# A change to a kernel

A Trainium2 kernel in Tile for eight cores. Each change is traced through the code before it is run; then its result is given, and at the end why.

## The inputs

From the reference program:

~~~python
kernel_name = 'mk_conv_attn_hybrid_d2_conv_nhwc256_8cb289'
~~~

The reference program's inputs, by name, type and shape, before any split over the cores:

~~~text
x: bfloat16 [8, 32, 32, 256]
L0_conv_conv_w: bfloat16 [3, 3, 256, 192]
L0_conv_conv_b: bfloat16 [192]
L0_conv_qkv_w: bfloat16 [256, 192]
L0_conv_qkv_b: bfloat16 [192]
L0_conv_attn_w: bfloat16 [64, 64]
L0_conv_attn_b: bfloat16 [64]
L0_conv_key_rel_w: bfloat16 [63, 8]
L0_conv_key_rel_h: bfloat16 [63, 8]
L1_attn_W_q: bfloat16 [256, 128]
L1_attn_W_k: bfloat16 [256, 128]
L1_attn_W_v: bfloat16 [256, 128]
L1_attn_W_o: bfloat16 [128, 256]
L1_attn_b_o: bfloat16 [256]
L1_ffn_Wr: bfloat16 [256, 8]
L1_ffn_br: bfloat16 [8]
L1_ffn_W1: bfloat16 [8, 256, 512]
L1_ffn_b1: bfloat16 [8, 512]
L1_ffn_W2: bfloat16 [8, 512, 256]
L1_ffn_b2: bfloat16 [8, 256]
L1_ffn_gamma: bfloat16 [256]
L1_ffn_beta: bfloat16 [256]
~~~

## The kernel

This version passes the check below. Parts that the changes do not touch are left out, as marked.

~~~python
import contextlib
import math
import numpy as np
import ml_dtypes
import concourse.bass as bass
from concourse import mybir
from concourse.replica_groups import (
    PhysicalAddress,
    get_dma_mask_from_physical,
    logical_to_physical_core_id,
)
F = mybir.ActivationFunctionType
A = mybir.AluOpType
X = mybir.AxisListType.X
f32 = mybir.dt.float32
bf16 = mybir.dt.bfloat16
u32 = mybir.dt.uint32
BF = ml_dtypes.bfloat16
def input_shard_spec():
    return {"x": (("core_a", "core_b", "hbm"), None, None, None)}
def _consts():
    p = np.arange(128)
    ident = np.eye(128, dtype=np.float32)
    gmat = (p[:, None] // 8 == p[None, :] // 8).astype(np.float32) / 8.0
    rmask = (p[:, None] % 8 == np.arange(8)[None, :]).astype(np.float32)
    vmask = (p[:, None] // 8 == np.arange(8)[None, :]).astype(np.float32)
    kqscale = np.where(p < 64, 1.0, 8.0 ** -0.5).astype(np.float32)[:, None]
    cf = np.concatenate([gmat, rmask, vmask, kqscale], axis=1).astype(np.float32)
    sta = np.zeros((128, 512), np.float32)
    for t in range(2):
        for jl in range(4):
            for q in range(128):
                col = jl * 128 + q
                sta[64 * t + 8 + q // 4, col] = 1.0
                sta[64 * t + 40 + 4 * (q % 4) + jl, col] = 1.0
    return ident, cf, sta
def kernel(tc, ins, outs):
    nc = tc.nc
    id_np, cf_np, sta_np = _consts()
    id_d = nc.inline_tensor(id_np.astype(BF), name="id_tab")
    cf_d = nc.inline_tensor(cf_np, name="cf_tab")
    sta_d = nc.inline_tensor(sta_np.astype(BF), name="sta_tab")
    E = mybir.EngineType
# ... lines 44 to 54 left out
    ):
        S3 = [128, 1536]
        def ps_s(shape, dt=f32):
            return pp.tile(shape, dt, tag="S", name="psS")
        def ps_a(shape, dt=f32):
            return pp.tile(shape, dt, tag="aux", name="psA")
        outer.enter_context(tc.manual_schedule(engines={E.PE, E.Activation, E.DVE}))
        inner.enter_context(tc.manual_schedule(engines={E.Pool, E.SP}))
        x_sb = wp.tile([128, 8, 256], bf16, name="x_sb", tag="xn2")
# ... lines 64 to 66 left out
        ident = cp.tile([128, 128], bf16, name="ident")
# ... lines 68 to 71 left out
        relw = cp.tile([63, 2, 8], bf16, name="relw")
        nc.sync.dma_start(out=relw[:, 0, :], in_=ins["L0_conv_key_rel_w"][:, :])
        nc.sync.dma_start(out=relw[:, 1, :], in_=ins["L0_conv_key_rel_h"][:, :])
        cf = cp.tile([128, cf_np.shape[1]], f32, name="cf")
        nc.sync.dma_start(out=cf[:], in_=cf_d[:, :])
        qkvw = cp.tile([128, 2, 192], bf16, name="qkvw")
        nc.scalar.dma_start(
            out=qkvw[:], in_=ins["L0_conv_qkv_w"][:, :].rearrange("(t c) o -> c t o", t=2)
        )
        colb = cp.tile([128, 2], bf16, name="colb")
        nc.gpsimd.dma_start(
            out=colb[0:64, 0:1], in_=ins["L0_conv_qkv_b"][0:64].rearrange("(h d o) -> d h o", d=8, o=1)
        )
        nc.gpsimd.dma_start(
            out=colb[64:128, 0:1], in_=ins["L0_conv_qkv_b"][64:128].rearrange("(h d o) -> d h o", d=8, o=1)
        )
        nc.gpsimd.dma_start(
            out=colb[0:64, 1:2], in_=ins["L0_conv_qkv_b"][128:192].rearrange("(p o) -> p o", o=1)
        )
        stc = cp.tile([128, 512], bf16, name="stc")
        nc.sync.dma_start(out=stc[:], in_=sta_d[:, :])
        attw = cp.tile([64, 64], bf16, name="attw")
        nc.sync.dma_start(out=attw[:], in_=ins["L0_conv_attn_w"][:, :])
        rowb = cp.tile([128, 4, 256], bf16, name="rowb")
        nc.sync.dma_start(
            out=rowb[:, 0, 0:192], in_=ins["L0_conv_conv_b"][:].unsqueeze(0).to_broadcast([128, 192])
        )
        nc.sync.dma_start(
            out=rowb[:, 0, 192:256], in_=ins["L0_conv_attn_b"][:].unsqueeze(0).to_broadcast([128, 64])
        )
        convw = cp.tile([128, 2, 9, 192], bf16, name="convw")
        for t in range(2):
            nc.sync.dma_start(
                out=convw[:, t, :, :],
                in_=ins["L0_conv_conv_w"][:, :, :, :].rearrange("a b (t c) o -> t c (a b) o", t=2)[t],
            )
        wq = cp.tile([128, 2, 128], bf16, name="wq")
        wk = cp.tile([128, 2, 128], bf16, name="wk")
        wv = cp.tile([128, 2, 128], bf16, name="wv")
        wo = cp.tile([128, 256], bf16, name="wo")
        wr = cp.tile([128, 2, 8], bf16, name="wr")
        br = cp.tile([1, 8], bf16, name="br")
        w1a = cp.tile([128, 8, 2, 512], bf16, name="w1a")
        w2a = cp.tile([128, 8, 4, 256], bf16, name="w2a")
        b1a = cp.tile([128, 8, 4], bf16, name="b1a")
        b1r = cp.tile([32, 128], bf16, name="b1r")
        b2a = cp.tile([1, 8, 256], bf16, name="b2a")
        def late_loads():
            for t_, nm in ((wv, "L1_attn_W_v"), (wq, "L1_attn_W_q"), (wk, "L1_attn_W_k")):
                nc.sync.dma_start(out=t_[:], in_=ins[nm][:, :].rearrange("(t c) o -> c t o", t=2))
            nc.sync.dma_start(out=wo[:], in_=ins["L1_attn_W_o"][:, :])
            nc.sync.dma_start(out=b1r[:], in_=ins["L1_ffn_b1"][:, :].rearrange("e (t f) -> (e t) f", t=4))
# ... lines 124 to 128 left out
            for e in range(0, 8, 4):
# ... lines 130 to 132 left out
                )
                nc.sync.dma_start(
                    out=w2a[:, e:e + 4, :, :],
                    in_=ins["L1_ffn_W2"][e:e + 4, :, :].rearrange("e (t c) f -> c e t f", t=4),
                )
        gmat = cf[:, 0:128]
        rmask = cf[:, 128:136]
        vmask = cf[:, 136:144]
        kqscale = cf[:, 144:145]
        xT = wp.tile([128, 2, 1024], bf16, name="xT", tag="xTn1")
        xp = wp.tile([128, 2, 10, 136], bf16, name="xp")
        sta = wp.tile([128, 8, 512], bf16, name="sta", tag="ev0")
        mov = wp.tile([128, 8, 1024], bf16, name="mov", tag="big")
        rel = wp.tile([128, 2, 2, 1024], bf16, name="rel", tag="ev1")
        t1 = wp.tile([128, 8, 256], f32, name="t1", tag="ev2")
        va = wp.tile([128, 8, 8, 65], bf16, name="va", tag="ev3")
        kq = wp.tile([128, 1024], bf16, name="kq")
        vT = wp.tile([64, 1024], bf16, name="vT")
        th = cp.tile([128, 63, 8], bf16, name="th")
        tx = cp.tile([128, 2, 32, 8], bf16, name="tx")
        qkvp = cp.tile([128, 2, 2, 8, 8], bf16, name="qkvp")
        bd = cp.tile([64, 8, 64], bf16, name="bd")
        epsc = cp.tile([128, 1], f32, name="epsc")
        mhalf = cp.tile([128, 4], f32, name="mhalf")
        epsr = cp.tile([128, 4], f32, name="epsr")
        colf = cp.tile([128, 3], f32, name="colf")
        relrep = wp.tile([63, 2, 2, 8, 8], bf16, name="relrep")
# ... lines 160 to 162 left out
        for ct in range(2):
            nc.gpsimd.memset(xp[:, ct, 1:9, 0:4], 0.0)
            nc.gpsimd.memset(xp[:, ct, 1:9, 132:136], 0.0)
            nc.gpsimd.memset(xp[:, ct, 0:10:9, :], 0.0)
        for k in range(2):
            for w in range(2):
                nc.gpsimd.tensor_copy(
                    relrep[:, k, w, :, :], relw[:, k, :].unsqueeze(2).to_broadcast([63, 8, 8])
                )
        for ct in range(2):
            for w in range(2):
                nc.gpsimd.tensor_copy(
                    qkvp[:, ct, w, :, :],
                    qkvw[:, ct, 64 * w:64 * w + 64].rearrange("p (h d) -> p d h", d=8),
                )
        nc.gpsimd.tensor_copy(colf[:, 0:1], colb[:, 0:1])
        nc.gpsimd.tensor_copy(colf[0:64, 1:2], colb[0:64, 1:2])
        nc.gpsimd.tensor_tensor(colf[:, 2:3], colf[:, 0:1], kqscale, op=A.mult)
        nc.gpsimd.memset(va[:, :, :, 64:65], 1.0)
        nc.gpsimd.tensor_copy(sta[:, 0, :], stc[:])
        nc.gpsimd.tensor_tensor(
            bd[:], attw[:].unsqueeze(1).to_broadcast([64, 8, 64]),
            vmask[0:64, :].unsqueeze(2).to_broadcast([64, 8, 64]), op=A.mult,
        )
        for h in range(1, 8):
            nc.gpsimd.tensor_copy(sta[:, h, :], stc[:])
        st6 = wp.tile([128, 2, 6], f32, name="st6")
        mv = wp.tile([128, 2], f32, name="mv")
        m2 = wp.tile([128, 2, 2], f32, name="m2")
        sums = wp.tile([128, 2], f32, name="sums")
        junk = wp.tile([128, 1024], bf16, name="junk")
        xps = [ps_a([128, 1024], bf16) for _ in range(2)]
        for kh in range(2):
            for ct in range(2):
                for k in range(4 * kh, 4 * kh + 4):
                    nc.tensor.transpose(
                        xps[ct][:, k * 128:(k + 1) * 128], x_sb[:, k, ct * 128:(ct + 1) * 128], ident[:]
                    )
        nc.scalar.activation(xT[:, 1, :], xps[1][:], F.Copy, accum_out=sums[:, 0:1])
        nc.scalar.activation(junk[:], xps[1][:], F.Square, scale=1.0 / 32.0, accum_out=m2[:, 1, 1:2])
        nc.vector.tensor_copy(xT[:, 0, :], xps[0][:])
        for hh in range(2):
            nc.vector.bn_stats(st6[:, hh, :], xT[:, 0, hh * 512:(hh + 1) * 512])
        nc.vector.bn_aggr(mv[:], st6[:])
        nc.vector.tensor_copy(m2[:, 0, 0:1], mv[:, 0:1])
        nc.vector.scalar_tensor_tensor(
            m2[:, 1, 0:1], mv[:, 0:1], mv[:, 0:1], mv[:, 1:2], op0=A.mult, op1=A.add
        )
        nc.vector.tensor_scalar(m2[:, 0, 1:2], sums[:, 0:1], 1.0 / 1024.0, None, op0=A.mult)
        twps = []
        for k in range(2):
            ps = ps_s([128, 63])
            nc.tensor.matmul(
                ps[:], relrep[:, k, :, :, :].rearrange("p w a b -> p (w a b)"), ident[0:63, 0:63], start=True, stop=True
            )
            twps.append(ps)
        gps = ps_a([128, 2, 2])
        nc.tensor.matmul(gps[:], gmat, m2[:], start=True, stop=True)
        gm = wp.tile([128, 2, 2], f32, name="gm")
        nc.vector.tensor_copy(gm[:], gps[:])
        gv = wp.tile([128, 3, 2], f32, name="gv")
        nc.vector.tensor_tensor(gv[:, 0, :], gm[:, 0, :], gm[:, 0, :], op=A.mult)
        nc.vector.tensor_tensor(gv[:, 1, :], gm[:, 1, :], gv[:, 0, :], op=A.subtract)
        nc.vector.tensor_scalar(gv[:, 1, :], gv[:, 1, :], 0.0, None, op0=A.max)
        nc.scalar.activation(gv[:, 2, :], gv[:, 1, :], F.Ln, bias=epsc[:, 0:1])
        ga = wp.tile([128, 2, 2], f32, name="ga")
        nc.scalar.activation(ga[:, 0, :], gv[:, 2, :], F.Exp, scale=-0.5)
        nc.vector.tensor_tensor(
            th[64:128, :, :], twps[1][64:128, :].unsqueeze(2).to_broadcast([64, 63, 8]),
            rmask[64:128, :].unsqueeze(1).to_broadcast([64, 63, 8]), op=A.mult,
        )
        for par in range(2):
            n = 32 - par
            nc.vector.tensor_tensor(
                tx[64:128, par, 0:n, :], twps[0][64:128, par:63:2].unsqueeze(2).to_broadcast([64, n, 8]),
                rmask[64:128, :].unsqueeze(1).to_broadcast([64, n, 8]), op=A.mult,
            )
        nc.vector.scalar_tensor_tensor(ga[:, 1, :], gm[:, 0, :], -1.0, ga[:, 0, :], op0=A.mult, op1=A.mult)
        for ct in range(2):
            nc.vector.tensor_scalar(
                xp[:, ct, 1:9, 4:132], xT[:, ct, :].rearrange("p (k r) -> p k r", k=8),
                ga[:, 0, ct:ct + 1], ga[:, 1, ct:ct + 1], op0=A.mult, op1=A.add,
            )
        for ct in range(2):
            x4 = xp[:, ct, :, :].rearrange("p s (y q) -> p s y q", q=4)
            nc.gpsimd.tensor_copy(x4[:, 0, 1:33, 1:4], x4[:, 8, 1:33, 0:3])
            nc.gpsimd.tensor_copy(x4[:, 9, 1:33, 0:3], x4[:, 1, 1:33, 1:4])
        nc.gpsimd.tensor_tensor(
            t1[:], x_sb[:], rowb[:, 0:1, :].to_broadcast([128, 8, 256]), op=A.add
        )
        ps = ps_s([128, 1024])
        for ct in range(2):
            for hh in range(2):
                nc.tensor.matmul(
                    ps[:, hh * 512:(hh + 1) * 512], qkvp[:, ct, :, :, :].rearrange("p w d h -> p (w d h)"), xp[:, ct, 1 + 4 * hh:5 + 4 * hh, 4:132],
                    start=ct == 0, stop=ct == 1,
                )
        nc.vector.tensor_scalar(
            kq[:, 0:512], ps[:, 0:512], colf[:, 0:1], kqscale, op0=A.add, op1=A.mult
        )
        nc.scalar.activation(
            kq[:, 512:1024], ps[:, 512:1024], F.Identity, bias=colf[:, 2:3], scale=kqscale
        )
        def rel_mm(half, kind, u, ps):
            qv = kq[64:128, :].rearrange("p (k y q) -> p k y q", k=8, q=4)[:, 4 * half:4 * half + 4]
            for i in range(32 if kind == 1 else 16):
                if kind == 1:
                    m = 31 - i + 16 * u
                    nc.tensor.matmul(
                        ps[:, i * 16:(i + 1) * 16],
                        th[64:128, m:m + 16, :].rearrange("p m h -> p (m h)"), qv[:, :, i, :],
                        start=True, stop=True,
                    )
                else:
                    k, q = i // 4, i % 4
                    m = 31 - (8 * q + 4 * half + k) + u
                    nc.tensor.matmul(
                        ps[:, i * 32:(i + 1) * 32],
                        tx[64:128, m % 2, m // 2:m // 2 + 16, :].rearrange("p m h -> p (m h)"),
                        qv[:, k, :, q], start=True, stop=True,
                    )
        def rel_evac(half, kind, u, ps, eng):
            r_ = rel[:, kind, u, half * 512:(half + 1) * 512].rearrange("p (k y q) -> p k y q", k=4, q=4)
            if kind == 1:
                o, i = r_.rearrange("p k y q -> p y k q"), ps.rearrange("p (y k q) -> p y k q", k=4, q=4)
            else:
                o, i = r_.rearrange("p k y q -> p k q y"), ps.rearrange("p (k q y) -> p k q y", k=4, q=4)
            if eng == "v":
                nc.vector.tensor_copy(o, i)
            else:
                nc.scalar.copy(o, i)
        def q_dma(eng, t):
            eng.dma_start(out=mov[64 * t:64 * t + 8, :, :], in_=kq[64:128, :])
        def k_dma(eng, t):
            eng.dma_start(
                out=sta[64 * t:64 * t + 8, :, :].rearrange("p h (j q) -> p h j q", j=4),
                in_=kq[0:64, :].rearrange("p (j t q) -> p t j q", t=2, q=128)[:, t],
            )
        def rel_dma(eng, half, kind, u, t):
            r0 = 64 * t + (8 + 16 * u if kind == 1 else 40)
            eng.dma_start(
                out=mov[r0:r0 + 16, :, half * 512:(half + 1) * 512],
                in_=rel[:, kind, u, half * 512:(half + 1) * 512],
            )
        for t in range(2):
            q_dma(nc.sync, t)
            k_dma(nc.sync, t)
        psh = ps_s([128, 2, 512])
        psw = ps_s([128, 2, 512])
        for u in range(2):
            rel_mm(0, 1, u, psh[:, u, :])
# ... lines 314 to 318 left out
        rel_evac(0, 0, 1, psw[:, 1, :], "s")
        rel_dma(nc.sync, 0, 1, 0, 0)
        rel_dma(nc.sync, 0, 1, 0, 1)
        rel_dma(nc.scalar, 0, 1, 1, 0)
        rel_dma(nc.scalar, 0, 1, 1, 1)
        rel_dma(nc.sync, 0, 0, 0, 0)
        rel_dma(nc.scalar, 0, 0, 1, 1)
        def vt_task(hh):
            ps = ps_a([64, 512])
            for ct in range(2):
                nc.tensor.matmul(
                    ps[:], qkvw[:, ct, 128:192], xp[:, ct, 1 + 4 * hh:5 + 4 * hh, 4:132],
                    start=ct == 0, stop=ct == 1,
                )
            nc.vector.tensor_scalar(vT[:, hh * 512:(hh + 1) * 512], ps[:], colf[0:64, 1:2], None, op0=A.add)
        def va_task(jt):
            ps = ps_a([128, 8, 64])
            nc.tensor.matmul(ps[:], vT[:, jt * 128:(jt + 1) * 128], bd[:], start=True, stop=True)
            nc.vector.tensor_copy(va[:, jt, :, 0:64], ps[:])
        def rel1_task(kind, u):
            ps = ps_a([128, 512])
            rel_mm(1, kind, u, ps[:])
            rel_evac(1, kind, u, ps[:], "v")
            for t in range(2):
                if kind == 1 or t == u:
                    rel_dma(nc.sync, 1, kind, u, t)
        def conv_piece(k, part, st):
            if part == 0:
                st["ps"] = ps_a([128, 192])
            ps = st["ps"]
            for n in range(part * 6, part * 6 + 6):
                tap, ct = n // 2, n % 2
                dy, dx = tap // 3, tap % 3
                nc.tensor.matmul(
                    ps[:], xp[:, ct, k + dx, 4 * dy:4 * dy + 128], convw[:, ct, tap, :],
                    start=n == 0, stop=n == 17,
                )
            if part == 2:
                nc.vector.tensor_tensor(t1[:, k, 0:192], ps[:], t1[:, k, 0:192], op=A.add)
        wvT = cp.tile([128, 256], bf16, name="wvT")
        wvo = cp.tile([128, 2, 256], bf16, name="wvo")
        def wvo_task(i):
            if i == 0:
                ps = ps_a([128, 256], bf16)
                for ct in range(2):
                    nc.tensor.transpose(ps[:, ct * 128:(ct + 1) * 128], wv[:, ct, :], ident[:])
                nc.vector.tensor_copy(wvT[:], ps[:])
            elif i < 3:
                ps = ps_a([128, 256])
                nc.tensor.matmul(ps[:], wvT[:, (i - 1) * 128:i * 128], wo[:], start=True, stop=True)
                nc.vector.tensor_copy(wvo[:, i - 1, :], ps[:])
            else:
                ps = ps_a([128, 32], bf16)
                nc.tensor.transpose(ps[:], b1r[:], ident[0:32, 0:32])
                nc.vector.tensor_copy(b1a[:].rearrange("p e t -> p (e t)"), ps[:])
        n1 = wp.tile([128, 8, 256], bf16, name="n1", tag="xTn1")
        n1T = wp.tile([128, 2, 1024], bf16, name="n1T", tag="n1Tw1")
        qT = wp.tile([128, 1024], bf16, name="qT")
        kT = wp.tile([128, 1024], bf16, name="kT")
        v2 = wp.tile([128, 8, 257], bf16, name="v2")
        nc.gpsimd.memset(v2[:, :, 256:257], 1.0)
        onec = cp.tile([128, 1], bf16, name="onec")
        nc.gpsimd.memset(onec[:], 1.0)
        onesr = cp.tile([1, 128], f32, name="onesr")
        nc.gpsimd.memset(onesr[:], 1.0)
        onesb = cp.tile([1, 128], bf16, name="onesb")
        nc.gpsimd.memset(onesb[:], 1.0)
        t2 = wp.tile([128, 8, 256], f32, name="t2")
        n2 = wp.tile([128, 8, 256], bf16, name="n2", tag="xn2")
        n2T = wp.tile([128, 2, 1024], bf16, name="n2T")
        def layernorm(src, ks, dst, on_act):
            n = len(ks)
            s6 = rp.tile([128, 4, 6], f32, tag="s6", name="s6")
            mvl = rp.tile([128, 4, 2], f32, tag="mvl", name="mvl")
            rst = rp.tile([128, 4, 2], f32, tag="rst", name="rst")
            for i, k in enumerate(ks):
                nc.vector.bn_stats(s6[:, i, :], src[:, k, :])
                nc.vector.bn_aggr(mvl[:, i, :], s6[:, i, :])
            if on_act:
                nc.scalar.activation(rst[:, 0:n, 0:1], mvl[:, 0:n, 1:2], F.Ln, bias=epsc[:, 0:1])
                nc.scalar.activation(rst[:, 0:n, 1:2], rst[:, 0:n, 0:1], F.Exp, scale=-0.5)
            else:
                nc.gpsimd.tensor_tensor(rst[:, 0:n, 0], mvl[:, 0:n, 1], epsr[:, 0:n], op=A.add)
                nc.gpsimd.tensor_tensor(rst[:, 0:n, 1], rst[:, 0:n, 0], mhalf[:, 0:n], op=A.pow)
            for i, k in enumerate(ks):
                nc.vector.tensor_scalar(
                    dst[:, k, :], src[:, k, :], mvl[:, i, 0:1], rst[:, i, 1:2], op0=A.subtract, op1=A.mult,
                )
        def transpose_ct(src, half, ct, dst, eng):
            ps = ps_a([128, 512], bf16)
            for kl in range(4):
                nc.tensor.transpose(
                    ps[:, kl * 128:(kl + 1) * 128], src[:, half * 4 + kl, ct * 128:(ct + 1) * 128], ident[:]
                )
            if eng == "v":
                nc.vector.tensor_copy(dst[:, ct, half * 512:(half + 1) * 512], ps[:])
            else:
                nc.scalar.copy(dst[:, ct, half * 512:(half + 1) * 512], ps[:])
        def proj_task(half, which, eng):
            w_, d_ = ((wk, kT), (wq, qT))[which]
            sl = slice(half * 512, half * 512 + 512)
            ps = ps_a([128, 512])
            for ct in range(2):
                nc.tensor.matmul(ps[:], w_[:, ct, :], n1T[:, ct, sl], start=ct == 0, stop=ct == 1)
            if eng == "v":
                nc.vector.tensor_copy(d_[:, sl], ps[:])
            else:
                nc.scalar.copy(d_[:, sl], ps[:])
        def v2_task(k):
            ps = ps_a([128, 256])
            for ct in range(2):
                nc.tensor.matmul(
                    ps[:], n1T[:, ct, k * 128:(k + 1) * 128], wvo[:, ct, :], start=ct == 0, stop=ct == 1
                )
            nc.vector.tensor_copy(v2[:, k, 0:256], ps[:])
        def base_task(half):
            sl = slice(half * 4, half * 4 + 4)
            nc.gpsimd.tensor_tensor(t1[:, sl, :], t1[:, sl, :], n1[:, sl, :], op=A.add)
            nc.gpsimd.tensor_tensor(
                t1[:, sl, :], t1[:, sl, :], rowb[:, 1:2, :].to_broadcast([128, 4, 256]), op=A.add
            )
        res = {}
        def pv0_task(h, half):
            ps = ps_a([128, 4, 65])
            for kl in range(4):
                for jt in range(8):
                    nc.tensor.matmul(
                        ps[:, kl, :], res[(0, half, h, jt)][:, kl * 128:(kl + 1) * 128], va[:, jt, h, :],
                        start=jt == 0, stop=jt == 7,
                    )
            rec = rp.tile([128, 4, 1], f32, tag="rec", name="rec")
            nc.vector.reciprocal(rec[:], ps[:, :, 64:65])
            for i in range(4):
                k = half * 4 + i
                nc.vector.scalar_tensor_tensor(
                    t1[:, k, 192:256], ps[:, i, 0:64], rec[:, i, :], t1[:, k, 192:256], op0=A.mult, op1=A.add
                )
        def pv1_piece(k):
            half, kl = k // 4, k % 4
            ps = ps_a([128, 257])
            for jt in range(8):
                nc.tensor.matmul(
                    ps[:], res[(1, half, 0, jt)][:, kl * 128:(kl + 1) * 128], v2[:, jt, :],
                    start=jt == 0, stop=jt == 7,
                )
            rec = rp.tile([128, 1], f32, tag="rec1", name="rec1")
            nc.vector.reciprocal(rec[:], ps[:, 256:257])
            nc.vector.scalar_tensor_tensor(
                t2[:, k, :], ps[:, 0:256], rec[:], t1[:, k, :], op0=A.mult, op1=A.add
            )
        urgent, lazy = [], []
        now = [0]
        def push(q, cost, f, *a, delay=0):
            q.append((now[0] + delay, cost, lambda: f(*a)))
        for hh in range(2):
            push(urgent, 440, vt_task, hh)
        for jt in range(8):
            push(urgent, 220, va_task, jt)
        def conv(k):
            st = {}
            for part in range(3):
                push(lazy, 480, conv_piece, k, part, st)
        conv(0)
        for kind in range(2):
            for u in range(2):
                push(lazy, 800 if kind else 400, rel1_task, kind, u)
        push(lazy, 1, late_loads)
        for k in range(1, 4):
            conv(k)
        push(lazy, 1, lambda: marks.add("conv0"))
        for i in range(4):
            push(lazy, 150, wvo_task, i)
        for k in range(4, 8):
            conv(k)
        marks = set()
        def take():
            for q in (urgent, lazy):
                for n, (w0, c, f) in enumerate(q):
                    if w0 <= now[0]:
                        del q[n]
                        return c, f
            return None
        def run_fill(budget):
            while budget > 0:
                nx = take()
                if nx is None:
                    break
                nx[1]()
                budget -= nx[0]
        def flush(q):
            while q:
                q.pop(0)[2]()
        def after_unit(u):
            layer, half, h, jt = u
            if jt != 7:
                return
            if layer == 0:
                push(urgent, 920, pv0_task, h, half)
                if half == 0 and h == 7:
                    while "conv0" not in marks:
                        lazy.pop(0)[2]()
                    def ln0():
                        layernorm(t1, range(4), n1, False)
                        base_task(0)
                    push(urgent, 1, ln0)
                    for ct in range(2):
                        push(lazy0, 250, transpose_ct, n1, 0, ct, n1T, "v", delay=5)
                    push(lazy0, 440, proj_task, 0, 0, "v", delay=6)
                    push(lazy0, 440, proj_task, 0, 1, "v", delay=7)
                    for k in range(4):
                        push(lazy0, 220, v2_task, k, delay=8)
                    lazy[0:0] = lazy0
            elif half == 0:
                for k in range(4):
                    push(urgent, 900, pv1_piece, k)
                def ln2a():
                    layernorm(t2, range(4), n2, False)
                push(urgent, 1, ln2a)
                for ct in range(2):
                    push(urgent, 250, transpose_ct, n2, 0, ct, n2T, "v", delay=5)
        lazy0 = []
        def logits(u, ps):
            layer, half, h, jt = u
            if layer == 0:
                t, jl = jt % 2, jt // 2
                nc.tensor.matmul(
                    ps, sta[64 * t:64 * t + 56, h, jl * 128:(jl + 1) * 128],
                    mov[64 * t:64 * t + 56, h, half * 512:(half + 1) * 512], start=True, stop=True,
                )
            else:
                nc.tensor.matmul(
                    ps, kT[:, jt * 128:(jt + 1) * 128], qT[:, half * 512:(half + 1) * 512], start=True, stop=True
                )
        u0 = [(0, half, h, jt) for half in range(2) for h in range(8) for jt in range(8)]
        u1 = [(1, 0, 0, jt) for jt in range(4)]
        u2 = [(1, 0, 0, jt) for jt in range(4, 8)] + [(1, 1, 0, jt) for jt in range(8)]
        def group(us):
            return [us[i:i + 3] for i in range(0, len(us), 3)]
        def emit_logits(grp):
            ps = ps_s(S3)
            for j, u in enumerate(grp):
                logits(u, ps[:, j * 512:(j + 1) * 512])
            return ps
        def emit_exp(grp, ps):
            pt = ptp.tile(S3, bf16, tag="pt", name="pt")
            n = 512 * len(grp)
            nc.scalar.activation(
                pt[:, 0:n], ps[:, 0:n], F.Exp, scale=1.0 if grp[0][0] == 0 else 128.0 ** -0.5
            )
            for j, u in enumerate(grp):
                res[u] = pt[:, j * 512:(j + 1) * 512]
        def run(groups, budget):
            pss = [emit_logits(g) for g in groups[:2]]
            for w, g in enumerate(groups):
                now[0] += 1
                emit_exp(g, pss[w])
                run_fill(budget)
                for u in g:
                    after_unit(u)
                if w + 2 < len(groups):
                    pss.append(emit_logits(groups[w + 2]))
        run(group(u0) + group(u1), 780)
        flush(urgent)
        flush(lazy)
        layernorm(t1, range(4, 8), n1, True)
        base_task(1)
        transpose_ct(n1, 1, 0, n1T, "v")
        transpose_ct(n1, 1, 1, n1T, "s")
        proj_task(1, 0, "v")
        proj_task(1, 1, "s")
        for k in range(4, 8):
            push(urgent, 220, v2_task, k)
        run(group(u2), 900)
        flush(urgent)
        for k in range(4, 8):
            pv1_piece(k)
        layernorm(t2, range(4, 8), n2, True)
        inner.close()
        mcf = wp.tile([128, 2], f32, name="mcf")
        ps = ps_a([128, 2])
        for ct in range(2):
# ... lines 600 to 604 left out
        wrf = cp.tile([128, 2, 8], f32, name="wrf")
        nc.vector.tensor_copy(wrf[:], wr[:])
        ps = ps_a([1, 8])
        for ct in range(2):
            nc.tensor.matmul(ps[:], mcf[:, ct:ct + 1], wrf[:, ct, :], start=ct == 0, stop=ct == 1)
        lg = wp.tile([1, 8], f32, name="lg")
        nc.vector.tensor_tensor(lg[:], ps[:], br[:], op=A.add)
        def softmax8(src, dst, nm):
            mx = wp.tile([1, 1], f32, name="mx" + nm)
            ss = wp.tile([1, 2], f32, name="ss" + nm)
            ex = wp.tile([1, 8], f32, name="ex" + nm)
            nc.vector.tensor_reduce(mx[:], src, axis=X, op=A.max, negate=True)
            nc.scalar.activation(ex[:], src, F.Exp, bias=mx[:], accum_out=ss[:, 0:1])
            nc.vector.reciprocal(ss[:, 1:2], ss[:, 0:1])
            nc.vector.tensor_scalar(dst, ex[:], ss[:, 1:2], None, op0=A.mult)
        rw = wp.tile([1, 8], f32, name="rw")
        softmax8(lg[:], rw[:], "a")
        for ct in range(2):
            transpose_ct(n2, 1, ct, n2T, "v")
        rall = wp.tile([1, 8, 8], f32, name="rall")
# ... lines 625 to 629 left out
        ld = wp.tile([1, 3, 8], f32, name="ld")
# ... lines 631 to 634 left out
        sc = wp.tile([1, 8], f32, name="sc")
        nc.vector.tensor_tensor(sc[:], rw[:], ld[:, 2, :], op=A.mult)
        r2 = wp.tile([1, 8], f32, name="r2")
        softmax8(sc[:], r2[:], "b")
        top = wp.tile([1, 8], f32, name="top")
        tix = wp.tile([1, 8], u32, name="tix")
        nc.vector.max_with_indices(top[:], tix[:], r2[:])
        ew = wp.tile([1, 4], f32, name="ew")
        nc.vector.tensor_scalar(ew[:, 2:3], top[:, 0:1], -1.0, None, op0=A.mult)
        es = wp.tile([1, 2], f32, name="es")
        nc.scalar.activation(ew[:, 0:2], top[:, 0:2], F.Exp, bias=ew[:, 2:3], accum_out=es[:, 0:1])
        nc.vector.reciprocal(es[:, 1:2], es[:, 0:1])
        tw2 = wp.tile([1, 2], f32, name="tw2")
        nc.vector.tensor_scalar(tw2[:], ew[:, 0:2], es[:, 1:2], None, op0=A.mult)
        nc.scalar.preload_act_table(F.Gelu)
        ps = ps_a([128, 2])
        nc.tensor.matmul(ps[:], onesr[:], tw2[:], start=True, stop=True)
        wb = wp.tile([128, 2], f32, name="wb")
        nc.vector.tensor_copy(wb[:], ps[:])
        w1s = wp.tile([128, 2, 2, 512], bf16, name="w1s", tag="n1Tw1")
        w2s = wp.tile([128, 2, 4, 256], bf16, name="w2s")
        b1s = wp.tile([128, 2, 4], f32, name="b1s")
        b2f = wp.tile([1, 256], f32, name="b2f")
        b2s = wp.tile([1, 256], bf16, name="b2s")
# ... lines 659 to 683 left out
        for half in range(2):
# ... lines 685 to 688 left out
        gam = cp.tile([128, 256], f32, name="gam")
        nc.gpsimd.tensor_copy(gam[:], rowb[:, 2, :])
        NCH = 4
        mine = [wp.tile([128, 2, 256], bf16, name="mine%d" % c) for c in range(NCH)]
        every = [wp.tile([128, 7, 2, 256], bf16, name="every%d" % c, tag="ev%d" % c) for c in range(NCH)]
        h2 = wp.tile([128, 2, 4, 1024], bf16, name="h2", tag="big")
        def experts_half(half):
            sl = slice(half * 512, half * 512 + 512)
            for e in range(2):
                for ft in range(4):
                    ps = ps_s([128, 512])
                    for ct in range(2):
                        nc.tensor.matmul(
                            ps[:], w1s[:, e, ct, ft * 128:(ft + 1) * 128], n2T[:, ct, sl],
                            start=ct == 0, stop=ct == 1,
                        )
                    nc.scalar.activation(h2[:, e, ft, sl], ps[:], F.Gelu, bias=b1s[:, e, ft:ft + 1])
        def out_tile(k, zt, s6, mvl):
            ps = ps_a([128, 256])
            nc.tensor.matmul(ps[:], onesb[:], b2s[:], start=True, stop=False)
            for e in range(2):
                for ft in range(4):
                    nc.tensor.matmul(
                        ps[:], h2[:, e, ft, k * 128:(k + 1) * 128], w2s[:, e, ft, :],
                        start=False, stop=e == 1 and ft == 3,
                    )
            nc.vector.tensor_tensor(zt[:, k % 2, :], ps[:], n2[:, k, :], op=A.add)
            nc.vector.bn_stats(s6[:, k % 2, :], zt[:, k % 2, :])
            nc.vector.bn_aggr(mvl[:, k % 2, :], s6[:, k % 2, :])
        with tc.collective(
            replica_groups=[list(range(8))], shared_outs=[e[:] for e in every], sems=NCH
        ) as cc:
            for c in range(NCH):
                if c % 2 == 0:
                    experts_half(c // 2)
                zt = rp.tile([128, 2, 256], f32, tag="zt", name="zt")
                s6 = rp.tile([128, 2, 6], f32, tag="zs6", name="zs6")
                mvl = rp.tile([128, 2, 2], f32, tag="zmv", name="zmv")
                rst = rp.tile([128, 2, 2], f32, tag="zrs", name="zrs")
# ... lines 728 to 762 left out
~~~

## The check

Each version is built for the chip and then run in the instruction-level simulator with its race detector on. The run must end, and the outputs must be finite and agree with the reference within bounds. A version can fail by a data race, a semaphore race, a deadlock, NaN or inf, wrong values, a read of memory that it has not written, or a refusal by the build. The simulator fills memory that was never written with NaN and refuses most reads of bytes that still belong to an earlier tile. Tile gives a tile its slot at its first write; tiles of one tag take their slots in the order in which the code first writes them, while other ready work may be reordered; a deadlock over slots is found when the kernel is built. The race detector takes semaphore waits and drains, with what follows from them, as order. Queue order serves between TensorE's matmuls and transposes, except in the row-tile case below; on another engine it does not order a compute instruction's write after an earlier compute instruction's read, whatever the distance. It also counts as data races, when nothing orders them, two engines on one PSUM bank and 32-partition quadrant, reads included; two matmuls from different row tiles of one tiling mode into one bank and quadrant; and two Pool instructions in which different Q7 cores both read or both write the same 16 partitions, the cores being counted from each operand's start partition. A wait on an engine's compute instruction covers its earlier compute instructions. Most reads of SBUF or PSUM bytes last written under another tensor's name are refused, padding included.

## Change 1, to the kernel above

~~~diff
--- before.py
+++ after.py
@@ -23,7 +23,7 @@
     ident = np.eye(128, dtype=np.float32)
     gmat = (p[:, None] // 8 == p[None, :] // 8).astype(np.float32) / 8.0
     rmask = (p[:, None] % 8 == np.arange(8)[None, :]).astype(np.float32)
-    vmask = (p[:, None] // 8 == np.arange(8)[None, :]).astype(np.float32)
+    vmask = np.repeat((p[:, None] % 32 == 8).astype(np.float32), 8, axis=1)
     kqscale = np.where(p < 64, 1.0, 8.0 ** -0.5).astype(np.float32)[:, None]
     cf = np.concatenate([gmat, rmask, vmask, kqscale], axis=1).astype(np.float32)
     sta = np.zeros((128, 512), np.float32)
@@ -85,25 +85,27 @@
         nc.gpsimd.dma_start(
             out=colb[64:128, 0:1], in_=ins["L0_conv_qkv_b"][64:128].rearrange("(h d o) -> d h o", d=8, o=1)
         )
-        nc.gpsimd.dma_start(
-            out=colb[0:64, 1:2], in_=ins["L0_conv_qkv_b"][128:192].rearrange("(p o) -> p o", o=1)
-        )
         stc = cp.tile([128, 512], bf16, name="stc")
         nc.sync.dma_start(out=stc[:], in_=sta_d[:, :])
-        attw = cp.tile([64, 64], bf16, name="attw")
-        nc.sync.dma_start(out=attw[:], in_=ins["L0_conv_attn_w"][:, :])
+        wproj = cp.tile([128, 8, 65], bf16, name="wproj")
+        nc.gpsimd.memset(wproj[:], 0.0)
+        vb = cp.tile([1, 64], bf16, name="vb")
         rowb = cp.tile([128, 4, 256], bf16, name="rowb")
-        nc.sync.dma_start(
-            out=rowb[:, 0, 0:192], in_=ins["L0_conv_conv_b"][:].unsqueeze(0).to_broadcast([128, 192])
-        )
-        nc.sync.dma_start(
-            out=rowb[:, 0, 192:256], in_=ins["L0_conv_attn_b"][:].unsqueeze(0).to_broadcast([128, 64])
-        )
+        nc.gpsimd.dma_start(out=vb[:], in_=ins["L0_conv_qkv_b"][128:192].unsqueeze(0))
+        nc.gpsimd.dma_start(out=rowb[0:1, 0, 0:192], in_=ins["L0_conv_conv_b"][:].unsqueeze(0))
         convw = cp.tile([128, 2, 9, 192], bf16, name="convw")
         for t in range(2):
             nc.sync.dma_start(
                 out=convw[:, t, :, :],
                 in_=ins["L0_conv_conv_w"][:, :, :, :].rearrange("a b (t c) o -> t c (a b) o", t=2)[t],
+            )
+        nc.sync.dma_start(
+            out=rowb[:, 0, 192:256], in_=ins["L0_conv_attn_b"][:].unsqueeze(0).to_broadcast([128, 64])
+        )
+        for c in range(4):
+            nc.sync.dma_start(
+                out=wproj[32 * c:32 * c + 8, :, 0:64],
+                in_=ins["L0_conv_attn_w"][:, :].rearrange("(h d) o -> d h o", d=8),
             )
         wq = cp.tile([128, 2, 128], bf16, name="wq")
         wk = cp.tile([128, 2, 128], bf16, name="wk")
@@ -145,13 +147,11 @@
         mov = wp.tile([128, 8, 1024], bf16, name="mov", tag="big")
         rel = wp.tile([128, 2, 2, 1024], bf16, name="rel", tag="ev1")
         t1 = wp.tile([128, 8, 256], f32, name="t1", tag="ev2")
-        va = wp.tile([128, 8, 8, 65], bf16, name="va", tag="ev3")
+        va = wp.tile([128, 8, 8, 32], bf16, name="va", tag="ev3")
         kq = wp.tile([128, 1024], bf16, name="kq")
-        vT = wp.tile([64, 1024], bf16, name="vT")
         th = cp.tile([128, 63, 8], bf16, name="th")
         tx = cp.tile([128, 2, 32, 8], bf16, name="tx")
         qkvp = cp.tile([128, 2, 2, 8, 8], bf16, name="qkvp")
-        bd = cp.tile([64, 8, 64], bf16, name="bd")
         epsc = cp.tile([128, 1], f32, name="epsc")
         mhalf = cp.tile([128, 4], f32, name="mhalf")
         epsr = cp.tile([128, 4], f32, name="epsr")
@@ -176,14 +176,10 @@
                     qkvw[:, ct, 64 * w:64 * w + 64].rearrange("p (h d) -> p d h", d=8),
                 )
         nc.gpsimd.tensor_copy(colf[:, 0:1], colb[:, 0:1])
-        nc.gpsimd.tensor_copy(colf[0:64, 1:2], colb[0:64, 1:2])
         nc.gpsimd.tensor_tensor(colf[:, 2:3], colf[:, 0:1], kqscale, op=A.mult)
-        nc.gpsimd.memset(va[:, :, :, 64:65], 1.0)
+        onesb = cp.tile([1, 128], bf16, name="onesb")
+        nc.gpsimd.memset(onesb[:], 1.0)
         nc.gpsimd.tensor_copy(sta[:, 0, :], stc[:])
-        nc.gpsimd.tensor_tensor(
-            bd[:], attw[:].unsqueeze(1).to_broadcast([64, 8, 64]),
-            vmask[0:64, :].unsqueeze(2).to_broadcast([64, 8, 64]), op=A.mult,
-        )
         for h in range(1, 8):
             nc.gpsimd.tensor_copy(sta[:, h, :], stc[:])
         st6 = wp.tile([128, 2, 6], f32, name="st6")
@@ -191,6 +187,13 @@
         m2 = wp.tile([128, 2, 2], f32, name="m2")
         sums = wp.tile([128, 2], f32, name="sums")
         junk = wp.tile([128, 1024], bf16, name="junk")
+        wz = wp.tile([128, 512], bf16, name="wz")
+        nc.vector.memset(wz[:], 0.0)
+        def warm(n):
+            ps = ps_s([128, 512])
+            for _ in range(n):
+                nc.tensor.matmul(ps[:], wz[:, 0:128], wz[:], start=True, stop=True)
+        warm(8)
         xps = [ps_a([128, 1024], bf16) for _ in range(2)]
         for kh in range(2):
             for ct in range(2):
@@ -216,6 +219,7 @@
                 ps[:], relrep[:, k, :, :, :].rearrange("p w a b -> p (w a b)"), ident[0:63, 0:63], start=True, stop=True
             )
             twps.append(ps)
+        warm(3)
         gps = ps_a([128, 2, 2])
         nc.tensor.matmul(gps[:], gmat, m2[:], start=True, stop=True)
         gm = wp.tile([128, 2, 2], f32, name="gm")
@@ -227,6 +231,12 @@
         nc.scalar.activation(gv[:, 2, :], gv[:, 1, :], F.Ln, bias=epsc[:, 0:1])
         ga = wp.tile([128, 2, 2], f32, name="ga")
         nc.scalar.activation(ga[:, 0, :], gv[:, 2, :], F.Exp, scale=-0.5)
+        nc.vector.scalar_tensor_tensor(ga[:, 1, :], gm[:, 0, :], -1.0, ga[:, 0, :], op0=A.mult, op1=A.mult)
+        for ct in range(2):
+            nc.vector.tensor_scalar(
+                xp[:, ct, 1:9, 4:132], xT[:, ct, :].rearrange("p (k r) -> p k r", k=8),
+                ga[:, 0, ct:ct + 1], ga[:, 1, ct:ct + 1], op0=A.mult, op1=A.add,
+            )
         nc.vector.tensor_tensor(
             th[64:128, :, :], twps[1][64:128, :].unsqueeze(2).to_broadcast([64, 63, 8]),
             rmask[64:128, :].unsqueeze(1).to_broadcast([64, 63, 8]), op=A.mult,
@@ -237,31 +247,24 @@
                 tx[64:128, par, 0:n, :], twps[0][64:128, par:63:2].unsqueeze(2).to_broadcast([64, n, 8]),
                 rmask[64:128, :].unsqueeze(1).to_broadcast([64, n, 8]), op=A.mult,
             )
-        nc.vector.scalar_tensor_tensor(ga[:, 1, :], gm[:, 0, :], -1.0, ga[:, 0, :], op0=A.mult, op1=A.mult)
-        for ct in range(2):
-            nc.vector.tensor_scalar(
-                xp[:, ct, 1:9, 4:132], xT[:, ct, :].rearrange("p (k r) -> p k r", k=8),
-                ga[:, 0, ct:ct + 1], ga[:, 1, ct:ct + 1], op0=A.mult, op1=A.add,
-            )
         for ct in range(2):
             x4 = xp[:, ct, :, :].rearrange("p s (y q) -> p s y q", q=4)
             nc.gpsimd.tensor_copy(x4[:, 0, 1:33, 1:4], x4[:, 8, 1:33, 0:3])
             nc.gpsimd.tensor_copy(x4[:, 9, 1:33, 0:3], x4[:, 1, 1:33, 1:4])
-        nc.gpsimd.tensor_tensor(
-            t1[:], x_sb[:], rowb[:, 0:1, :].to_broadcast([128, 8, 256]), op=A.add
-        )
-        ps = ps_s([128, 1024])
+        warm(9)
+        kps = [ps_a([128, 512]) for _ in range(2)]
         for ct in range(2):
             for hh in range(2):
                 nc.tensor.matmul(
-                    ps[:, hh * 512:(hh + 1) * 512], qkvp[:, ct, :, :, :].rearrange("p w d h -> p (w d h)"), xp[:, ct, 1 + 4 * hh:5 + 4 * hh, 4:132],
+                    kps[hh][:], qkvp[:, ct, :, :, :].rearrange("p w d h -> p (w d h)"),
+                    xp[:, ct, 1 + 4 * hh:5 + 4 * hh, 4:132],
                     start=ct == 0, stop=ct == 1,
                 )
         nc.vector.tensor_scalar(
-            kq[:, 0:512], ps[:, 0:512], colf[:, 0:1], kqscale, op0=A.add, op1=A.mult
+            kq[:, 0:512], kps[0][:], colf[:, 0:1], kqscale, op0=A.add, op1=A.mult
         )
         nc.scalar.activation(
-            kq[:, 512:1024], ps[:, 512:1024], F.Identity, bias=colf[:, 2:3], scale=kqscale
+            kq[:, 512:1024], kps[1][:], F.Identity, bias=colf[:, 2:3], scale=kqscale
         )
         def rel_mm(half, kind, u, ps):
             qv = kq[64:128, :].rearrange("p (k y q) -> p k y q", k=8, q=4)[:, 4 * half:4 * half + 4]
@@ -304,9 +307,43 @@
                 out=mov[r0:r0 + 16, :, half * 512:(half + 1) * 512],
                 in_=rel[:, kind, u, half * 512:(half + 1) * 512],
             )
+        def conv_piece(k, part, st):
+            if part == 0:
+                st["ps"] = ps_a([128, 192])
+                nc.tensor.matmul(st["ps"][:], onesb[:], rowb[0:1, 0, 0:192], start=True, stop=False)
+            ps = st["ps"]
+            for n in range(part * 6, part * 6 + 6):
+                tap, ct = n // 2, n % 2
+                dy, dx = tap // 3, tap % 3
+                nc.tensor.matmul(
+                    ps[:], xp[:, ct, k + dx, 4 * dy:4 * dy + 128], convw[:, ct, tap, :],
+                    start=False, stop=n == 17,
+                )
+            if part == 2:
+                nc.vector.tensor_tensor(t1[:, k, 0:192], ps[:], x_sb[:, k, 0:192], op=A.add)
+        def v_task():
+            ps = ps_a([128, 8, 64])
+            for k in range(8):
+                nc.tensor.matmul(ps[:, k, :], onesb[:], vb[:], start=True, stop=False)
+                for ct in range(2):
+                    nc.tensor.matmul(
+                        ps[:, k, :], xp[:, ct, 1 + k, 4:132], qkvw[:, ct, 128:192], start=False, stop=ct == 1
+                    )
+            nc.vector.tensor_copy(va[:, :, :, 0:8], ps[:].rearrange("p k (h d) -> p k h d", d=8))
+        def early_conv(k):
+            st = {}
+            for part in range(3):
+                conv_piece(k, part, st)
         for t in range(2):
-            q_dma(nc.sync, t)
-            k_dma(nc.sync, t)
+            q_dma(nc.gpsimd, t)
+            k_dma(nc.gpsimd, t)
+        nc.gpsimd.memset(va[:, :, :, 9:32], 0.0)
+        nc.gpsimd.memset(va[:, :, :, 8:9], 1.0)
+        nc.gpsimd.tensor_copy(wproj[:, :, 64], vmask)
+        nc.gpsimd.tensor_tensor(
+            t1[:, :, 192:256], x_sb[:, :, 192:256], rowb[:, 0:1, 192:256].to_broadcast([128, 8, 64]), op=A.add
+        )
+        early_conv(1)
         psh = ps_s([128, 2, 512])
         psw = ps_s([128, 2, 512])
         for u in range(2):
@@ -323,18 +360,9 @@
         rel_dma(nc.scalar, 0, 1, 1, 1)
         rel_dma(nc.sync, 0, 0, 0, 0)
         rel_dma(nc.scalar, 0, 0, 1, 1)
-        def vt_task(hh):
-            ps = ps_a([64, 512])
-            for ct in range(2):
-                nc.tensor.matmul(
-                    ps[:], qkvw[:, ct, 128:192], xp[:, ct, 1 + 4 * hh:5 + 4 * hh, 4:132],
-                    start=ct == 0, stop=ct == 1,
-                )
-            nc.vector.tensor_scalar(vT[:, hh * 512:(hh + 1) * 512], ps[:], colf[0:64, 1:2], None, op0=A.add)
-        def va_task(jt):
-            ps = ps_a([128, 8, 64])
-            nc.tensor.matmul(ps[:], vT[:, jt * 128:(jt + 1) * 128], bd[:], start=True, stop=True)
-            nc.vector.tensor_copy(va[:, jt, :, 0:64], ps[:])
+        v_task()
+        early_conv(2)
+        early_conv(3)
         def rel1_task(kind, u):
             ps = ps_a([128, 512])
             rel_mm(1, kind, u, ps[:])
@@ -342,19 +370,6 @@
             for t in range(2):
                 if kind == 1 or t == u:
                     rel_dma(nc.sync, 1, kind, u, t)
-        def conv_piece(k, part, st):
-            if part == 0:
-                st["ps"] = ps_a([128, 192])
-            ps = st["ps"]
-            for n in range(part * 6, part * 6 + 6):
-                tap, ct = n // 2, n % 2
-                dy, dx = tap // 3, tap % 3
-                nc.tensor.matmul(
-                    ps[:], xp[:, ct, k + dx, 4 * dy:4 * dy + 128], convw[:, ct, tap, :],
-                    start=n == 0, stop=n == 17,
-                )
-            if part == 2:
-                nc.vector.tensor_tensor(t1[:, k, 0:192], ps[:], t1[:, k, 0:192], op=A.add)
         wvT = cp.tile([128, 256], bf16, name="wvT")
         wvo = cp.tile([128, 2, 256], bf16, name="wvo")
         def wvo_task(i):
@@ -381,8 +396,6 @@
         nc.gpsimd.memset(onec[:], 1.0)
         onesr = cp.tile([1, 128], f32, name="onesr")
         nc.gpsimd.memset(onesr[:], 1.0)
-        onesb = cp.tile([1, 128], bf16, name="onesb")
-        nc.gpsimd.memset(onesb[:], 1.0)
         t2 = wp.tile([128, 8, 256], f32, name="t2")
         n2 = wp.tile([128, 8, 256], bf16, name="n2", tag="xn2")
         n2T = wp.tile([128, 2, 1024], bf16, name="n2T")
@@ -439,13 +452,22 @@
             )
         res = {}
         def pv0_task(h, half):
+            ps = ps_a([128, 512])
+            for rd in range(2):
+                for c in range(4):
+                    nc.tensor.matmul(
+                        ps[32 * c:32 * c + 32, :], va[:, 4 * rd + c, h, :], res[(0, half, h, 4 * rd + c)],
+                        start=rd == 0, stop=rd == 1,
+                    )
+            o = rp.tile([128, 512], bf16, tag="o", name="o")
+            nc.vector.tensor_copy(o[:], ps[:])
+            return o
+        def proj0_task(h, half, o):
             ps = ps_a([128, 4, 65])
             for kl in range(4):
-                for jt in range(8):
-                    nc.tensor.matmul(
-                        ps[:, kl, :], res[(0, half, h, jt)][:, kl * 128:(kl + 1) * 128], va[:, jt, h, :],
-                        start=jt == 0, stop=jt == 7,
-                    )
+                nc.tensor.matmul(
+                    ps[:, kl, :], o[:, kl * 128:(kl + 1) * 128], wproj[:, h, :], start=True, stop=True
+                )
             rec = rp.tile([128, 4, 1], f32, tag="rec", name="rec")
             nc.vector.reciprocal(rec[:], ps[:, :, 64:65])
             for i in range(4):
@@ -470,10 +492,6 @@
         now = [0]
         def push(q, cost, f, *a, delay=0):
             q.append((now[0] + delay, cost, lambda: f(*a)))
-        for hh in range(2):
-            push(urgent, 440, vt_task, hh)
-        for jt in range(8):
-            push(urgent, 220, va_task, jt)
         def conv(k):
             st = {}
             for part in range(3):
@@ -483,8 +501,6 @@
             for u in range(2):
                 push(lazy, 800 if kind else 400, rel1_task, kind, u)
         push(lazy, 1, late_loads)
-        for k in range(1, 4):
-            conv(k)
         push(lazy, 1, lambda: marks.add("conv0"))
         for i in range(4):
             push(lazy, 150, wvo_task, i)
@@ -513,20 +529,21 @@
             if jt != 7:
                 return
             if layer == 0:
-                push(urgent, 920, pv0_task, h, half)
+                def pv():
+                    o = pv0_task(h, half)
+                    push(urgent, 140, proj0_task, h, half, o, delay=1)
+                    if h == 7 and half == 0:
+                        push(urgent, 1, ln0, delay=2)
+                push(urgent, 540, pv)
                 if half == 0 and h == 7:
                     while "conv0" not in marks:
                         lazy.pop(0)[2]()
-                    def ln0():
-                        layernorm(t1, range(4), n1, False)
-                        base_task(0)
-                    push(urgent, 1, ln0)
                     for ct in range(2):
-                        push(lazy0, 250, transpose_ct, n1, 0, ct, n1T, "v", delay=5)
-                    push(lazy0, 440, proj_task, 0, 0, "v", delay=6)
-                    push(lazy0, 440, proj_task, 0, 1, "v", delay=7)
+                        push(lazy0, 250, transpose_ct, n1, 0, ct, n1T, "v", delay=7)
+                    push(lazy0, 440, proj_task, 0, 0, "v", delay=8)
+                    push(lazy0, 440, proj_task, 0, 1, "v", delay=9)
                     for k in range(4):
-                        push(lazy0, 220, v2_task, k, delay=8)
+                        push(lazy0, 220, v2_task, k, delay=10)
                     lazy[0:0] = lazy0
             elif half == 0:
                 for k in range(4):
@@ -537,6 +554,9 @@
                 for ct in range(2):
                     push(urgent, 250, transpose_ct, n2, 0, ct, n2T, "v", delay=5)
         lazy0 = []
+        def ln0():
+            layernorm(t1, range(4), n1, False)
+            base_task(0)
         def logits(u, ps):
             layer, half, h, jt = u
             if layer == 0:
@@ -578,7 +598,8 @@
                 if w + 2 < len(groups):
                     pss.append(emit_logits(groups[w + 2]))
         run(group(u0) + group(u1), 780)
-        flush(urgent)
+        while urgent:
+            flush(urgent)
         flush(lazy)
         layernorm(t1, range(4, 8), n1, True)
         base_task(1)
~~~

### Trace

1. Hunks in order.
 - `vmask` becomes 1 where p % 32 == 8, repeated over 8 columns.
 - The `colb` column 1 load and `attw` go. `wproj` [128,8,65], `vb` [1,64], a one-row load of `rowb[0:1, 0, 0:192]` and four `wproj` loads come in.
 - `va` shrinks to [128,8,8,32]; `vT` and `bd` go.
 - `onesb` moves up; the `colf` column 1 copy goes.
 - `wz` and `warm(n)` (PSUM tag S) come in, called as `warm(8)`, `warm(3)`, `warm(9)`.
 - The normalisation writing `xp` moves ahead of the `th` and `tx` products.
 - `kps` (two aux tiles) replaces one S tile.
 - `conv_piece` adds its bias by matmul; `v_task` and `early_conv` are new; q/k DMAs move to Pool.
 - `pv0_task` splits into column-tiled sums plus `proj0_task`; pushes and delays change; `urgent` is flushed in a loop.

2. Attention data path. `va[:, k, h, 0:8]` takes channel h*8+d from `v_task`, whose lhsT `xp[:, ct, 1 + k, 4:132]` puts position r of slab k on partition r. The removed `vT` used column k*128+r and `bd` selected p // 8 == h, so the key and channel order agrees. Column 8 is 1 and columns 9:32 are 0, each written by Pool before the tasks. For c = 0 the PSUM rows are 0..7 sums, 8 denominator, 9..31 zero; for c = 3 they begin at 96. `wproj[32c+d, h, 0:64]` is `attn_w[h*8+d]`; column 64 is 1 only at rows 8, 40, 72, 104. The product gives numerator and denominator in the old [128,4,65] shape.

3. Do the four column groups in one bank destroy each other with `start=rd == 0`? The outputs `ps[32 * c:32 * c + 32, :]` are four different quadrants. The Trainium skill's PSUM page gives the zero region as the bank times the quadrants written, and calls groups in different quadrants independent. All use K=128, so row tiles do not differ. In `v_task`, eight groups share one bank (8*64*4 = 2048 bytes), but group k is finished before group k+1 clears the bits; the cleared data stays. No fault here.

4. Is anything read unwritten? `rowb[:, 0, 0:192]` now exists only in row 0; `conv_piece` reads `rowb[0:1, 0, 0:192]`, and the `t1` add reads 192:256, loaded on all rows. `t1[:, k, 0:192]` is written by the conv add from `x_sb`; k = 0 is lazy before "conv0", 1 to 3 are early, 4 to 7 lazy. `n2` shares tag xn2 with `x_sb`, and its first write, `ln2a`, follows `flush(lazy)`, so the late `x_sb` reads stand earlier. `wproj` is zeroed whole, then loaded in parts; Tile orders those overlapping writes. `vb` and `onesb` are written before `v_task`.

5. Task queue. `pv` pushes `proj0_task` with delay 1, and `ln0` after it with delay 2, so `t1` half 0 is complete in code order. For h = 7, half = 1 `pv` may run inside `flush(urgent)`; the popped task appends and the loop continues until empty. `take` cannot place `ln0` before its projection. Late loads are partly unseen; nothing in the diff turns on them.

6. PSUM slots of tag S. `S3 = [128, 1536]` f32 is 6144 bytes, three banks. Slots of one tag take the size of the largest tile, and PSUM has 8 banks. Three S slots would need 9 banks, so the tag has at most two, whatever the left-out pool line says. `xps` and `kps` each hold two aux tiles of one bank, which fits 6 + 2.

7. First S tiles in code order: `warm(8)` tile W0, `twps[0]`, `twps[1]`, then W1 of `warm(3)`. W0 takes slot 0. `twps[0]` takes slot 1. `twps[1]` takes slot 0 once W0's eight matmuls are done; nothing reads W0. W1 then needs a slot from `twps[0]` or `twps[1]`.

8. When do those end? `twps[1]` is last read by `th[64:128, :, :], twps[1][64:128, :]...`, `twps[0]` by the two `tx` products, all on VectorE. In the code these follow `nc.vector.tensor_copy(gm[:], gps[:])`, the `gv` operations, `ga` and now also the two `xp` normalisations.

9. What does `gps` need? `nc.tensor.matmul(gps[:], gmat, m2[:], ...)` stands directly after `warm(3)` on TensorE. Is there an escape by reordering? The code enters `tc.manual_schedule(engines={E.PE, E.Activation, E.DVE})`, by its name and by the hand-made interleaving in `run` an issue order kept as written for these engines. Under that order:
 - W1's first matmul waits for release of a `twps` tile;
 - the release waits for `th` or `tx` on VectorE;
 - VectorE reaches them only after `gm`, which waits for `gps`;
 - `gps` is queued behind W1's matmuls on TensorE.
 The cycle closes. In the old code no S tile was first written between `twps` and the `th`/`tx` reads; the next was the [128,1024] tile after them, so it had no such cycle. If scheduling were free, `gps` (tag aux) could pass W1 and the cycle would break.

10. The other warm calls. `warm(8)` meets empty slots. `warm(9)` comes after the `th`/`tx` reads in code, and VectorE can reach those without it, so it closes. `psh` and `psw` follow it with slots freed by readers already behind them. `kps` needs two aux slots, freed by `gps` and `xps` readers earlier in order. `early_conv(1)` takes an aux slot after a `kps` reader that waits for no later TensorE work.

11. Weighing. The numerics, start flags, bytes and new operands trace clean. The single fault is the third S tile in `warm(3)`, placed while both S slots are held by `twps` tiles whose readers depend on the matmul behind it. It does not depend on data, and a slot cycle is found while the kernel is built. The remaining doubt is whether the manual schedule truly pins TensorE and VectorE in code order. The forecast is a deadlock over PSUM slots.

Verdict before the run: it deadlocks (chance of passing: 14 in 100).

### Result

The version deadlocked.

~~~text
concourse.bass_interp.DeadlockException: Deadlock detected!
Tile psS_248 (needed by I-249, InstMatmult from kernel.py::195) is waiting for a slot of tag 'S' of pool 'ps' (bufs=2); all of that tag's slots are held by psS_244, psS_246.
If the tiles on a line above must be live at the same time, raise bufs= for their tag or give some of them another tag.
Core 0, ins I-250, InstMatmult from kernel.py::195 deadlocked waiting for instruction I-249, InstMatmult from kernel.py::195 to start in instruction I-250
Core 0, ins I-251, InstMatmult from kernel.py::195 deadlocked waiting for instruction I-250, InstMatmult from kernel.py::195 to start in instruction I-251
Core 0, ins I-253, InstMatmult from kernel.py::224 deadlocked waiting for instruction I-251, InstMatmult from kernel.py::195 to start in instruction I-253
Core 0, ins I-255, InstTensorCopy from kernel.py::226 deadlocked waiting for instruction I-253, InstMatmult from kernel.py::224 to complete in instruction I-255
Core 0, ins I-257, InstTensorTensor from kernel.py::228 deadlocked waiting for instruction I-255, InstTensorCopy from kernel.py::226 to complete in instruction I-257
Core 0, ins I-258, InstTensorTensor from kernel.py::229 deadlocked waiting for instruction I-255, InstTensorCopy from kernel.py::226 to complete in instruction I-258
Core 0, ins I-258, InstTensorTensor from kernel.py::229 deadlocked waiting for instruction I-257, InstTensorTensor from kernel.py::228 to complete in instruction I-258
Core 0, ins I-259, InstTensorScalarPtr from kernel.py::230 deadlocked waiting for instruction I-258, InstTensorTensor from kernel.py::229 to complete in instruction I-259
Core 0, ins I-260, InstActivation from kernel.py::231 deadlocked waiting for instruction I-259, InstTensorScalarPtr from kernel.py::230 to complete in instruction I-260
Core 0, ins I-262, InstActivation from kernel.py::233 deadlocked waiting for instruc
~~~

## Trying a fix

Steps 7 to 9 found it: psS_248 is the tile of `warm(3)`, psS_244 and psS_246 are `twps`, and I-253 is the `gps` matmul behind I-249. The repair gives this warm-up a slot that `th` and `tx` do not release.

~~~diff
--- before.py
+++ after.py
@@ -190,6 +190,6 @@
         wz = wp.tile([128, 512], bf16, name="wz")
         nc.vector.memset(wz[:], 0.0)
-        def warm(n):
-            ps = ps_s([128, 512])
+        def warm(n, mk=ps_s):
+            ps = mk([128, 512])
             for _ in range(n):
                 nc.tensor.matmul(ps[:], wz[:, 0:128], wz[:], start=True, stop=True)
@@ -220,5 +220,5 @@
             )
             twps.append(ps)
-        warm(3)
+        warm(3, ps_a)
         gps = ps_a([128, 2, 2])
         nc.tensor.matmul(gps[:], gmat, m2[:], start=True, stop=True)
~~~

The warm-up tile now follows the `xps` pair in tag aux. Their readers on ScalarE and VectorE stand before the `gps` matmul and need nothing from it, so the cycle is gone. The tile is one bank, the size aux already has. `kps` reuses the slots of the warm-up and `gps`, and `warm(9)` stays safe behind `th` and `tx`. The remaining risk is a fault in the long rest of the change that the deadlock hid. Chance of passing: 76 in 100.

The patched version passed the check.

The run confirms that the whole version passes with the warm-up tile of `warm(3)` in tag aux; the patched version was not run on a chip. The patch cures the slot cycle and keeps all three warm-up matmuls. These matmuls now wait for a slot that an `xps` tile held, and so for the readers of that tile. `warm(9)` stays in S behind a `twps` reader; no printed line makes that a cycle.

## Why change 1 failed

The deciding rule is the check's: a tile gets its slot at its first write, and a slot comes free only when the accesses of the tile that holds it are done. Under the manual schedule, a first write that waits for a slot also holds what is queued behind it on TensorE. Before the change the next S tile after `twps` was `ps_s([128, 1024])`, first written after the `th` and `tx` reads, so nothing those reads needed stood behind it.

On a chip. The build stops while the instructions are being ordered, so no program exists and nothing reaches a chip.

The trace in hindsight. Step 11's "third S tile" is the fourth in step 7's list, the third only beside the two live `twps`. Step 10 says that readers free the slots of `psh` and `psw`; the tile of `warm(9)` has no reader, so its slot is freed when its own matmuls end, and the conclusion there stands. Steps 6 to 9 decided it, and they hold.

Step 9 rested on a guess, that `manual_schedule` pins TensorE and VectorE in code order; the message settles it for TensorE, since the `gps` matmul waits for the last warm matmul to start. The printed part of the message ends before the `th` and `tx` reads, which take no data from `gm`; that they wait behind it in VectorE's order is inferred from the deadlock. The pool line is left out, so step 6 inferred its bound from bank sizes, and the message's bufs=2 bears it out. The failing run never reached the S tiles of `warm(9)` and after, closed in step 10; the patched version leaves them in S and passes, which supports that step.

To carry over. When a change adds a tile to a shared tag, count that tag's slots at the tile's first write, and check whether the accesses that must end before one comes free wait, directly or through others, for an instruction held behind that write.
